# A change to a kernel

A Trainium2 kernel in raw Bass. Each change is traced through the code before it is run; then its result is given, and at the end why.

## The inputs

From the reference program:

~~~python
kernel_name = 'mk_adaln_ffn_d1_seqx_r8_59e4d1'
~~~

The reference program's inputs, by name, type and shape:

~~~text
x: float32 [16, 128, 256]
cond_2048: float32 [16, 256]
L0_cond_ada_w: float32 [256, 1536]
L0_cond_ada_b: float32 [1536]
L0_cond_qkv_w: float32 [256, 6144]
L0_cond_qkv_b: float32 [6144]
L0_cond_out_w: float32 [2048, 256]
L0_cond_out_b: float32 [256]
L0_cond_ffn_w1: float32 [256, 1024]
L0_cond_ffn_b1: float32 [1024]
L0_cond_ffn_w2: float32 [1024, 256]
L0_cond_ffn_b2: float32 [256]
L0_ffn_attn_norm_w: float32 [256]
L0_ffn_q_w: float32 [2048, 256]
L0_ffn_k_w: float32 [512, 256]
L0_ffn_v_w: float32 [512, 256]
L0_ffn_o_w: float32 [256, 2048]
L0_ffn_q_norm_w: float32 [128]
L0_ffn_k_norm_w: float32 [128]
L0_ffn_ffn_norm_w: float32 [256]
L0_ffn_gate_w: float32 [8, 256]
L0_ffn_wg: float32 [8, 176, 256]
L0_ffn_wu: float32 [8, 176, 256]
L0_ffn_wd: float32 [8, 256, 176]
~~~

## The kernel

This version passes the check below. Parts that the changes do not touch are left out, as marked.

~~~python
import concourse.bass as bass
from concourse import mybir
from contextlib import ExitStack
F32 = mybir.dt.float32
F32R = mybir.dt.float32r
BF16 = mybir.dt.bfloat16
I32 = mybir.dt.int32
U32 = mybir.dt.uint32
ALU = mybir.AluOpType
ACT = mybir.ActivationFunctionType
X = mybir.AxisListType.X
B, T, D = 16, 128, 256
P = 128
KD = D // P
GB = 4
NG = B // GB
GT = GB * T
H, DH = 16, 128
# ... lines 19 to 21 left out
NF = F1 // P
E, I = 8, 176
IC = I // 2
# ... lines 25 to 37 left out
KB = 1024
def program(nc, ins, out):
    ctx = ExitStack()
    with ctx:
        place = {}
        cursor = [16512]
        def sb(name, shape, dtype=F32, at=None):
            size = 2 if dtype is BF16 else 4
            for n in shape[1:]:
                size *= n
            size = -(-size // 32) * 32
            if at is None:
                at = cursor[0]
                cursor[0] += size
            place[name] = (at, at + size)
            return nc.alloc_sbuf_tensor_at(name, shape, dtype, offset=at)
        def sem(name):
            return ctx.enter_context(nc.semaphore(name))
        xres = sb("xres", [P, B, D])
        act_t = sb("act_t", [P, KD, B * T])
        cur_hi = sb("cur_hi", [P, KD, GT], F32R)
        cur_lo = sb("cur_lo", [P, KD, GT], F32R)
        gate = sb("gate", [P, GB, D])
        xn = sb("xn", [P, GB, D], at=place["gate"][0])
# ... lines 62 to 79 left out
        W = cursor[0]
# ... lines 81 to 114 left out
        ffn_in = [(cur_hi, cur_lo), (odd_hi, odd_lo)]
# ... lines 116 to 133 left out
        k_t = sb("k_t", [P, 2, HKV * T], at=W2 + 20 * KB)
        v2 = sb("v2", [P, 2, HKV * DH], at=W2 + 24 * KB)
        p2 = sb("p2", [P, 2, REP, T], at=W2 + 32 * KB)
        pt2 = sb("pt2", [P, REP * T], at=W2 + 36 * KB)
        o2_hi = sb("o2_hi", [P, REP * T], F32R, at=W2 + 40 * KB)
        o2_lo = sb("o2_lo", [P, REP * T], F32R, at=W2 + 42 * KB)
        cos_sin = sb("cos_sin", [P, 2, DH], at=W2 + 44 * KB)
        mask = sb("mask", [P, REP * T], BF16, at=W2 + 45 * KB)
        ident_b = sb("ident_b", [P, P], BF16, at=W2 + 46 * KB)
        mask_f = sb("mask_f", [P, T], at=W2 + 46 * KB + 256)
        small = W2 + 46 * KB + 768
        q_ms = sb("q_ms", [P, 2, REP], at=small)
        q_ve = sb("q_ve", [P, 2, REP], at=small + 32)
        rq = sb("rq", [P, 4, REP], at=small + 64)
        k_ms = sb("k_ms", [P, HKV], at=small + 128)
        k_ve = sb("k_ve", [P, HKV], at=small + 160)
        rk = sb("rk", [P, HKV], at=small + 192)
# ... lines 151 to 159 stand in the diff
        w_row = sb("w_row", [P, D], at=W + 24 * KB)
        code_i = sb("code_i", [P, GB + 1], I32, at=W + 25 * KB)
        code = sb("code", [P, GB + 1], at=W + 25 * KB + 32)
        low = sb("low", [P, GB, E - 1], at=W + 25 * KB + 64)
        etile = sb("etile", [P, NT], at=W + 25 * KB + 256)
        goal = sb("goal", [P, 12], U32, at=W + 25 * KB + 512)
        e16 = sb("e16", [P, E], at=W + 25 * KB + 576)
        first = sb("first", [P, 3 * E], at=W + 25 * KB + 608)
        more = sb("more", [P, 2 * E], at=W + 25 * KB + 704)
        ends = sb("ends", [P, 2 * E], at=W + 25 * KB + 768)
        skip = sb("skip", [P, 2 * E], at=W + 25 * KB + 832)
        total = sb("total", [P, E], at=W + 25 * KB + 896)
        full = sb("full", [P, E], at=W + 25 * KB + 928)
        rows = sb("rows", [P, GB, DW], at=place["gate"][0])
        tri_f = sb("tri_f", [P, P], at=W + 26 * KB)
        tri = sb("tri", [P, P], BF16, at=W + 26 * KB + 512)
        ones = sb("ones", [P, P], BF16, at=W + 26 * KB + 768)
        iota_i = sb("iota_i", [P, 32], I32, at=W + 27 * KB)
        iota = sb("iota", [P, 32], at=W + 27 * KB + 128)
        before = sb("before", [P, E, E], at=W + 27 * KB + 256)
# ... lines 180 to 189 left out
        index = sb("index", [P, 2, B], U32, at=W + 31 * KB + 640)
        weight = sb("weight", [P, 2, B], at=W + 31 * KB + 768)
        tile_f = sb("tile_f", [P, K2], at=W + 31 * KB + 896)
        tile_e = sb("tile_e", [P, NT], I32, at=W + 27 * KB + 768)
        e_base = sb("e_base", [P, E], at=W + 30 * KB + 896)
        acc = sb("acc", [P, E], at=W + 30 * KB + 928)
        base_i = sb("base_i", [P, NT], I32, at=W + 26 * KB)
        base_f = sb("base_f", [P, K2], at=W + 26 * KB + 192)
        quot = sb("quot", [P, K2], at=W + 26 * KB + 288)
        over = sb("over", [P, K2], at=W + 26 * KB + 384)
        match = sb("match", [P, 2, BA, E], at=place["gt"][0])
        passed = [sb(f"passed{p}", [P, k, n], at=a) for p, (k, n, a) in enumerate((
            (K0, E - 1, place["gt"][0]), (K1, E - 1, place["gt"][0]), (K2, 2 * E - 1, early)))]
        ahead = [sb(f"ahead{p}", [P, k, n], at=a) for p, (k, n, a) in enumerate((
            (K0, E - 1, place["eq"][0]), (K1, E - 1, place["eq"][0]), (K2, 2 * E - 1, early + 2 * KB)))]
        above = sb("above", [P, E, B], at=place["gt"][0])
# ... lines 206 to 213 stand in the diff
        eo = sb("eo", [P, NO, D], at=W2 + 4 * KB)
        got_t = sb("got_t", [P, B, 2, D], at=W + 80 * KB)
        x0 = sb("x0", [P, B, D], at=W2 + 16 * KB)
        bank = [ctx.enter_context(nc.psum_tensor(f"bank{i}", [P, 512], F32)) for i in range(8)]
        xs_dram = nc.dram_tensor("token_scratch", (ROWS, DW), F32).ap()
        y_dram = nc.dram_tensor("expert_scratch", (B * 2 * T, D), F32).ap()
        gates_dram = nc.dram_tensor("gates_scratch", (B, 2, D), F32).ap()
        d_x = [sem(f"d_x{g}") for g in range(NG)]
        d_first, d_small = sem("d_first"), sem("d_small")
        d_ada1, d_ada2, d_bg = sem("d_ada1"), sem("d_ada2"), sem("d_bg")
        d_ring = [sem(f"d_ring{c}") for c in range(H // 2)]
        d_pair0 = sem("d_pair0")
        PAIR = 48
        RING0 = (PAIR - 16, PAIR, PAIR, PAIR)
        d_scratch = sem("d_scratch")
        d_gate = sem("d_gate")
        d_wq, d_wkv, d_oproj, d_rope = sem("d_wq"), sem("d_wkv"), sem("d_oproj"), sem("d_rope")
        d_w3 = [sem(f"d_w3{k}") for k in range(KD)]
        d_wd, d_router = sem("d_wd"), sem("d_router")
        d_send = [sem(f"d_send{c}") for c in range(3)]
        SENT = 16 * 2 * GB
        d_eo = [sem(f"d_eo{s}") for s in range(6)]
        d_w1, d_w2 = sem("d_w1"), sem("d_w2")
        got_at = [(d_w1, 16), (d_w2, 16), (d_wq, 16), (d_wkv, 16), (d_oproj, 16), (d_ada1, 16), (d_ada2, 16), (d_rope, 32),
                  (d_first, 48), (d_gate, 16 * 2 * NG), (d_router, 32), (d_wd, 16)] + [(d, PAIR) for d in d_ring[4:8]]
        d_out = sem("d_out")
        consts, ada_p, ada_s, bq_s = sem("consts"), sem("ada_p"), sem("ada_s"), sem("bq_s")
        w_hi1, w_lo1 = sem("w_hi1"), sem("w_lo1")
        w_lo1p = sem("w_lo1p")
        def lo1(c, i):
            return (w_lo1p, 3 * c + i + 1) if c < 2 else (w_lo1, 3 * (c - 2) + i + 1)
        w_hi2, w_lo2 = sem("w_hi2"), sem("w_lo2")
        n_bn, n_st, n_ve, n_rs, n_xn, n_tp, n_ev = (
            sem(f"n_{x}") for x in ("bn", "st", "ve", "rs", "xn", "tp", "ev"))
        n_m2 = sem("n_m2")
        c_hi, c_lo = sem("c_hi"), sem("c_lo")
        a_qp, a_kp, a_vp, a_sp, a_tp, a_pvp, a_op = (
            sem(f"a_{x}") for x in ("qp", "kp", "vp", "sp", "tp", "pvp", "op"))
        a_q, a_k, a_v, a_mx, a_ex, a_ri, a_pn, a_pt, a_oh, a_ol = (
            sem(f"a_{x}") for x in ("q", "k", "v", "mx", "ex", "ri", "pn", "pt", "oh", "ol"))
        r_gb, r_b, r_mul, r_x = sem("r_gb"), sem("r_b"), sem("r_mul"), sem("r_x")
        f_up, f_dp, f_g, f_h, f_l = (sem(f"f_{x}") for x in ("up", "dp", "g", "h", "l"))
        w_ohi3, w_olo3 = sem("w_ohi3"), sem("w_olo3")
        w_hi3, w_lo3, g_tab = sem("w_hi3"), sem("w_lo3"), sem("g_tab")
        g_kp, g_vp, g_qp, g_tp, g_qtp, g_op, g_pvp, g_ktp, g_sp = (
            sem(f"g_{x}") for x in ("kp", "vp", "qp", "tp", "qtp", "op", "pvp", "ktp", "sp"))
        g_ex, g_ksq, g_sq, g_ph, g_vh, g_qt, g_oh, g_kt = (
            sem(f"g_{x}") for x in ("ex", "ksq", "sq", "ph", "vh", "qt", "oh", "kt"))
        g_x, g_mx, g_nb, g_kb, g_qb, g_ks, g_kr, g_ss, g_ri, g_ol = (
# ... lines 263 to 275 stand in the diff
        S_PLACE0 = (0, GS, 2 * GS + L0, 3 * GS + L0 + L1)
        S_PLACE = [s + GS for s in S_PLACE0]
        S_LIST = (S_PLACE[1] + L0, S_PLACE[2] + L1, S_PLACE[3] + L2)
        S_WEIGHT, S_WEIGHT1 = S_LIST[2] + 3, S_LIST[2] + 6
        sent = [(d_send[0], SENT), (d_send[0], 2 * SENT), (d_send[1], SENT), (d_send[2], SENT)]
        block = ctx.enter_context(nc.Block())
        class NormJob:
            def __init__(self, n, g, kind, part):
                self.n, self.g, self.kind, self.part = n, g, kind, part
        def background_norm(g, h, first):
            if first and 3 <= h < 3 + 4 * (NG - 1):
                return NormJob(1 + (h - 3) // 4, 1 + (h - 3) // 4, 0, (h - 3) % 4)
            if not first and 3 <= h < 7:
                return NormJob(NG + g - 1, g - 1, 1, h - 3)
            return None
        class Step:
# ... lines 292 to 295 left out
            def new(self):
                return self.u < 4 * GB
            def live(self, k):
                return self.had(k) and self.u - k < 4 * GB
            def had(self, k):
                return self.u >= k or not self.first
        DRAIN = range(4 * GB, 4 * GB + 6)
        TILES = 2
        FIRST = len(DRAIN) - TILES
        def attention2(step, expert=None):
            for u in range(4 * GB):
                step(Step(0, u, True))
            for g in range(1, NG):
                for u in range(4 * GB):
                    step(Step(g, u, False))
            for u in DRAIN:
# ... lines 312 to 319 stand in the diff
            if i == 0:
                return [w[:, hs].rearrange("p h c k d -> p (h c k d)") for w in (wqk_lo, wqk_raw, wqk_hi)]
            if i == 1:
                return [w[:, :, cs] for w in (wv_lo, wv_raw, wv_hi)]
            return [w[:, hs] for w in (wo_lo, wo_raw, wo_hi)]
        def span(t, k, g, b0=0, nb=GB):
            return t[:, k, bass.ds((g * GB + b0) * T, nb * T)]
        def split_products(hi_l, lo_l, hi_r, lo_r):
            return ((hi_l, hi_r), (hi_l, lo_r), (lo_l, hi_r))
        @block.sync
        def _(sp):
            def load_x(g):
                sp.dma_start(xres[:, g * GB:(g + 1) * GB, :],
                             ins["x"][g * GB:(g + 1) * GB].rearrange("b t d -> t b d")).then_inc(d_x[g], 16)
            def load_pair(c):
                hs, cs = slice(2 * c, 2 * c + 2), slice(2 * DH * c, 2 * DH * (c + 1))
                sp.dma_start(wqk_raw[:, hs], ins["wqk"][:, hs]).then_inc(d_ring[c] if c else d_pair0, 16)
                sp.dma_start(wv_raw[:, :, cs], ins["wv"][:, :, cs]).then_inc(d_ring[c], 16)
                sp.dma_start(wo_raw[:, hs], ins["wo"][:, hs]).then_inc(d_ring[c], 16)
            load_x(0)
            sp.dma_start(cond_t[:], ins["cond_t"]).then_inc(d_first, 16)
            sp.dma_start(ada_bt[:], ins["ada_bt"]).then_inc(d_first, 16)
            sp.dma_start(bqkv[:], ins["bqkv"]).then_inc(d_first, 16)
            load_pair(0)
            load_pair(1)
            sp.dma_start(ada_w[:, :, 2 * D:], ins["ada_w"][:, :, 2 * D:]).then_inc(d_ada2, 16)
            sp.dma_start(ada_bg[:], ins["ada_bg"]).then_inc(d_bg, 16)
# ... lines 347 to 349 left out
            sp.dma_start(b1[:], ins["b1"]).then_inc(d_small, 16)
            sp.dma_start(norm_w[:], ins["norm_w"]).then_inc(d_small, 16)
            sp.dma_start(obias[:], ins["out_b"].partition_broadcast(P)).then_inc(d_small, 16)
# ... lines 353 to 359 left out
            for g in range(1, NG):
                sp.wait_ge(n_tp, 2 * (NG + g))
                sp.dma_start(gate[:], gates_dram[bass.ds(g * GB, GB), 0, :].partition_broadcast(P)).then_inc(d_gate, 16)
            sp.wait_ge(a_kp, 3 * H + 8)
            sp.dma_start(w1_raw[:], ins["w1"]).then_inc(d_w1, 16)
            sp.dma_start(w2_raw[:], ins["w2"]).then_inc(d_w2, 16)
            sp.wait_ge(a_vp, NG * H)
            sp.dma_start(wkv_raw[:], ins["wkv"]).then_inc(d_wkv, 16)
            sp.dma_start(wq_raw[:], ins["wq"]).then_inc(d_wq, 16)
            sp.wait_ge(a_op, NG * H)
            sp.dma_start(wo2_raw[:], ins["wo2"]).then_inc(d_oproj, 16)
            sp.dma_start(rope[:], ins["qk_norm"].partition_broadcast(P)).then_inc(d_rope, 16)
            sp.dma_start(cos_sin[:], ins["cos_sin"]).then_inc(d_rope, 16)
            sp.wait_ge(r_b, BIASED)
            sp.dma_start(obias[:], ins["b2"].partition_broadcast(P)).then_inc(d_small, 16)
            sp.wait_ge(n_tp, 2 * (2 * NG))
            sp.dma_start(gate[:], gates_dram[0:GB, 1, :].partition_broadcast(P)).then_inc(d_gate, 16)
            for g in range(1, NG):
                sp.wait_ge(n_tp, 2 * (2 * NG + g))
# ... lines 379 to 392 stand in the diff
                    sp.wait_ge(s_v, S_LIST[0])
                    sp.wait_ge(*sent[1])
                if i == T1:
                    sp.wait_ge(s_v, S_LIST[1])
                    sp.wait_ge(*sent[2])
                if i == T2:
                    sp.wait_ge(s_v, S_LIST[2])
                    sp.wait_ge(*sent[3])
                if i >= NX:
                    sp.wait_ge(e_xp, i - NX + 1)
                    sp.wait_ge(s_goal, i - NX + 1)
                at = sp.value_load(base_i[0:1, i:i + 1], min_val=0, max_val=ROWS - P)
                sp.dma_start(xs[:, i % NX], xs_dram[bass.ds(at, P)]).then_inc(d_ring[i % NX], 16)
            def load_result(b):
                if b == 0:
                    sp.wait_ge(g_op, NG * 4 * GB)
# ... lines 409 to 417 left out
            def load_input(g):
# ... lines 419 to 421 left out
                sp.dma_start(x0[:, g * GB:(g + 1) * GB],
                             ins["x"][g * GB:(g + 1) * GB].rearrange("b t d -> t b d")).then_inc(d_x[g], 16)
# ... lines 424 to 427 left out
            sp.dma_start(wd[:], ins["wd"]).then_inc(d_wd, 16)
# ... lines 429 to 442 left out
        def _(pool):
# ... lines 444 to 461 left out
            for c, i in ((c, i) for c in range(2) for i in range(3)):
                lo, raw, hi = pair_part(c, i)
# ... lines 464 to 466 left out
                nc.gpsimd.tensor_tensor(lo, raw, hi.bitcast(F32), ALU.subtract).then_inc(w_lo1p, 1)
            def sequence_bias(g, b):
# ... lines 469 to 473 left out
                xs = xres[:, bass.ds(g * GB + b, 1), :].rearrange("p a d -> p (a d)")
# ... lines 475 to 492 left out
            def attention1(g, first):
                for h in range(H):
# ... lines 495 to 504 left out
                    if g == NG - 1 and h == 12:
                        pool.wait_ge(w_hi2, 1)
                        nc.gpsimd.tensor_tensor(w1_lo[:, 0:NF // 2], w1_raw[:, 0:NF // 2],
                                                w1_hi[:, 0:NF // 2].bitcast(F32), ALU.subtract).then_inc(w_lo2, 1)
# ... lines 509 to 522 left out
            def send(r, j):
# ... lines 524 to 528 left out
                nc.gpsimd.indirect_dma_start(
                    out=xs_dram, out_offset=bass.IndirectOffsetOnAxis(ap=index[:, k, r * GB + b:r * GB + b + 1], axis=0),
# ... lines 531 to 546 left out
            def step(s):
# ... lines 548 to 567 left out
                                            ALU.mult).then_inc(g_pn, 1)
                if s.new():
                    pool.wait_ge(g_ss, n + 1)
                    if s.had(2):
                        pool.wait_ge(g_rq, n - 1)
                    nc.gpsimd.tensor_tensor(q_ve[:, s.u % 2], q_ms[:, s.u % 2], eps[:, 0:REP], ALU.add).then_inc(g_qv, 1)
                    pool.wait_ge(g_qv, n + 1)
                    if s.had(4):
                        pool.wait_ge(g_ex, n - 3)
                    nc.gpsimd.tensor_tensor(rq[:, s.u % 4], q_ve[:, s.u % 2], neg_half[:, 0:REP], ALU.pow).then_inc(g_rq, 1)
                if new_seq and not (s.first and s.u in (0, 4)):
                    keys_power()
                if s.first and s.u == 1:
                    gated_bias(NG - 1)
                if s.first and s.u == 2:
                    add_bias(NG - 1)
                if s.first and s.u == 9:
# ... lines 585 to 595 stand in the diff
                    for j in range(2):
                        send(NG - 2, j)
                if s.u == 4 * GB + 2:
                    for j in range(2, 5):
                        send(NG - 2, j)
                if s.u == 4 * GB + 3:
                    for j in range(5, 8):
                        send(NG - 2, j)
                if s.u == 4 * GB + 5:
                    norm(4 * NG - 1, True)
            def deliver(i):
                pool.wait_ge(e_o, i + 1)
                pool.wait_ge(s_goal, i + 1)
                nc.gpsimd.indirect_dma_start(
                    out=y_dram, out_offset=bass.IndirectOffsetOnAxis(ap=goal[:, i % 12:i % 12 + 1], axis=0),
                    in_=eo[:, i % NO], in_offset=None, bounds_check=2 * T * B - 1, oob_is_err=False).then_inc(d_eo[i % NO], 16)
            def add_input(g):
# ... lines 613 to 631 left out
        def _(act):
# ... lines 633 to 635 left out
            def cur_ahead(g, k):
                act.wait_ge(n_ev, 2 * (NG + g + 2))
                nc.scalar.activation(ffn_in[(g + 1) % 2][0][:, k], act_t[:, k, bass.ds((g + 1) % NG * GT, GT)],
                                     ACT.Copy).then_inc(c_hi, 1)
            def cur(c, g):
                for k in range(KD):
                    nc.scalar.activation(cur_hi[:, k], act_t[:, k, bass.ds(g * GT, GT)], ACT.Copy).then_inc(c_hi, 1)
            def split_pair(c):
# ... lines 644 to 652 left out
                nc.scalar.activation(wqk_hi[:, hs], wqk_raw[:, hs], ACT.Copy).then_inc(w_hi1, 1)
                if c == 0:
# ... lines 655 to 661 left out
                    for k in range(KD):
                        nc.scalar.activation(cur_hi[:, k], act_t[:, k, 0:GT], ACT.Copy).then_inc(c_hi, 1)
                    act.wait_ge(d_ring[0], PAIR - 16)
                nc.scalar.activation(wv_hi[:, :, cs], wv_raw[:, :, cs], ACT.Copy).then_inc(w_hi1, 1)
                nc.scalar.activation(wo_hi[:, hs], wo_raw[:, hs], ACT.Copy).then_inc(w_hi1, 1)
            nc.scalar.dma_start(ada_w[:, :, 0:2 * D], ins["ada_w"][:, :, 0:2 * D]).then_inc(d_ada1, 16)
            act.wait_ge(d_first, 48)
            nc.scalar.activation(bqkv[:, 0], bqkv[:, 0], ACT.Copy, scale=SCALE).then_inc(bq_s, 1)
# ... lines 670 to 684 left out
            def attention1(g, first):
                for h in range(H):
# ... lines 687 to 705 left out
                    nc.scalar.activation(v1[:, h // 2 % 2, h % 2 * 2:h % 2 * 2 + 2],
                                         bank[2][:].rearrange("p (b d) -> p b d", b=2), ACT.Copy).then_inc(a_v, 1)
# ... lines 708 to 711 left out
            def split2(weights, half):
                hi, raw, d = ((w1_hi, w1_raw, d_w1), (w2_hi, w2_raw, d_w2))[weights]
# ... lines 714 to 716 left out
                nc.scalar.activation(hi[:, fs], raw[:, fs], ACT.Copy).then_inc(w_hi2, 1)
# ... lines 718 to 722 left out
            def split3(c):
                act.wait_ge(d_wkv, 16)
                nc.scalar.activation(wkv_hi[:, :, bass.ds(c * 256, 256)], wkv_raw[:, :, bass.ds(c * 256, 256)],
                                     ACT.Copy).then_inc(w_hi3, 1)
                act.wait_ge(d_wq, 16)
                nc.scalar.activation(wq_hi[:, :, bass.ds(c * 512, 512)], wq_raw[:, :, bass.ds(c * 512, 512)],
                                     ACT.Copy).then_inc(w_hi3, 1)
            def split_out(c):
                act.wait_ge(d_oproj, 16)
                nc.scalar.activation(wo2_hi[:, bass.ds(c * 4, 4)], wo2_raw[:, bass.ds(c * 4, 4)],
                                     ACT.Copy).then_inc(w_ohi3, 1)
# ... lines 734 to 741 left out
            def h_round(m, f, first):
# ... lines 743 to 745 left out
                nc.scalar.activation(h_hi[:, f % 2], hf[:, f % 2], ACT.Copy).then_inc(f_h, 1)
# ... lines 747 to 773 left out
            def step(s):
# ... lines 775 to 805 left out
                if s.live(5):
# ... lines 807 to 809 left out
                    nc.scalar.activation(o2_hi[:], bank[6][:], ACT.Copy).then_inc(g_oh, 1)
                if s.live(1):
# ... lines 812 to 814 left out
                    nc.scalar.activation(q_t[:, (s.u - 1) % 2], bank[4][:], ACT.Copy).then_inc(g_qt, 1)
                if s.live(4):
                    act.wait_ge(g_tp, n - 3)
                    if s.had(5):
                        act.wait_ge(g_pvp, n - 4)
                    nc.scalar.activation(pt2[:], bank[5][:], ACT.Copy).then_inc(g_ph, 1)
                if new_seq:
                    act.wait_ge(g_vp, s.seq + 1)
                    if s.first and s.u == 4:
                        act.wait_ge(r_b, BIASED + NG)
                    if s.had(8):
                        act.wait_ge(g_pvp, 4 * (s.seq - 1))
                    nc.scalar.activation(v2[:, s.b % 2], bank[2][:], ACT.Copy).then_inc(g_vh, 1)
                if s.new() and s.kv == 1:
                    act.wait_ge(g_ktp, s.seq + 1)
                    if s.had(8):
                        act.wait_ge(g_sp, 4 * (s.seq - 1))
# ... lines 832 to 853 stand in the diff
                    act.wait_ge(e_h, i - 1)
                nc.scalar.activation(sg[:, i % 2], bank[1 + i % 2][:, 0:I], ACT.Silu).then_inc(e_sg, 1)
            def h_out(i):
                act.wait_ge(e_hp, i + 1)
                if i >= 2:
                    act.wait_ge(e_dp, i - 1)
                nc.scalar.activation(ht[:, i % 2], bank[3][0:IC, 0:D], ACT.Copy).then_inc(e_hh, 1)
            def expert_out(i):
                act.wait_ge(e_dp, i + 1)
                if i == 0:
                    act.wait_ge(g_qr, NG * 4 * GB)
                    act.wait_ge(g_ss, NG * 4 * GB)
                if i >= NO:
                    act.wait_ge(d_eo[i % NO], 16 * (i // NO))
                nc.scalar.activation(eo[:, i % NO], bank[4 + i % 2][:, 0:D], ACT.Copy).then_inc(e_o, 1)
            def row_half(n, k, src):
                act.wait_ge(n_tp, 2 * n + k + 1)
                nc.scalar.activation(h_t[:, k], src[:], ACT.Copy).then_inc(n_ev, 1)
            def expert(i):
# ... lines 873 to 879 stand in the diff
                    gate_silu(i - 1)
                if i == 7 - TILES:
                    load_table(ACT.Exp)
                if 0 <= i - 2 < NT:
                    h_out(i - 2)
                if 0 <= i - 3 < NT:
                    expert_out(i - 3)
            attention2(step)
            for i in range(FIRST, NT + 3):
                expert(i)
        @block.vector
        def _(dve):
            def norm_stats(g):
                for b in range(GB):
                    last = nc.vector.bn_stats(bn[:, b], xres[:, bass.ds(g * GB + b, 1), :].rearrange("p a d -> p (a d)"))
                last.then_inc(n_bn, 1)
# ... lines 896 to 899 left out
            def norm_apply(n, g):
                dve.wait_ge(n_rs, n + 1)
                for b in range(GB):
                    last = nc.vector.tensor_scalar(xn[:, b], xres[:, bass.ds(g * GB + b, 1), :].rearrange("p a d -> p (a d)"),
                                                   mv[:, b, 0:1], rstd[:, b:b + 1], ALU.subtract, ALU.mult)
                last.then_inc(n_xn, 1)
            def norm_apply_rms(n, g):
                dve.wait_ge(n_rs, n + 1)
                for b in range(GB):
                    last = nc.vector.tensor_scalar(xn[:, b], xres[:, bass.ds(g * GB + b, 1), :].rearrange("p a d -> p (a d)"),
                                                   rstd[:, b:b + 1], None, ALU.mult)
                last.then_inc(n_xn, 1)
            def norm_rows(n, g):
                dve.wait_ge(n_rs, n + 1)
                dve.wait_ge(d_router, 32)
                for b in range(GB):
                    last = nc.vector.scalar_tensor_tensor(
                        out=rows[:, b, 0:D], in0=xres[:, bass.ds(g * GB + b, 1), :].rearrange("p a d -> p (a d)"),
# ... lines 918 to 926 left out
            def norm_ada(n, g, k, kind, src):
                dve.wait_ge(n_tp, 2 * n + k + 1)
                for b in range(GB):
                    last = nc.vector.tensor_scalar(span(act_t, k, g, b, 1), src[:, b * T:(b + 1) * T],
                                                   ada_t[:, 2 * kind + 1, k, bass.ds(g * GB + b, 1)],
                                                   ada_t[:, 2 * kind, k, bass.ds(g * GB + b, 1)], ALU.mult, ALU.add)
                last.then_inc(n_ev, 1)
            def routing_part(r, part, src=None):
                p = probs[:]
                wide = [P, GB, E]
                if part == 0:
# ... lines 938 to 941 left out
                    nc.vector.tensor_tensor(p, lg, r4[:, 0].unsqueeze(2).broadcast_to(wide), ALU.subtract).then_inc(t_v0, 1)
# ... lines 943 to 977 left out
                if part == 4:
# ... lines 979 to 988 left out
                    nc.vector.tensor_tensor(comb[:, bass.ds(r * GB, GB), :], p, r4[:, 1].unsqueeze(2).broadcast_to(wide),
                                            ALU.mult).then_inc(t_cb, 1)
            def place_rows(r, part):
# ... lines 992 to 1012 left out
                inc(nc.vector.tensor_tensor(tw[:, 0], tw[:, 0], tw[:, 1], ALU.subtract))
# ... lines 1014 to 1021 left out
            def list_steps(p):
# ... lines 1023 to 1044 left out
                def counted():
# ... lines 1046 to 1052 left out
                    inc(nc.vector.tensor_tensor(extra, whole, used, ALU.subtract))
# ... lines 1054 to 1070 left out
                def experts():
# ... lines 1072 to 1082 left out
                    inc(nc.vector.tensor_tensor(end[:, 0:m - 1], used[:, 1:m], whole[:, 0:m - 1], ALU.subtract))
# ... lines 1084 to 1123 left out
            def cur_rest_ahead(g, k):
                hi, lo = ffn_in[(g + 1) % 2]
                dve.wait_ge(c_hi, KD * (NG + g + 1) + k + 1)
                nc.vector.tensor_tensor(lo[:, k], act_t[:, k, bass.ds((g + 1) % NG * GT, GT)], hi[:, k].bitcast(F32),
                                        ALU.subtract).then_inc(c_lo, 1)
            def cur_rest(c, g):
                for k in range(KD):
                    dve.wait_ge(c_hi, KD * c + k + 1)
                    nc.vector.tensor_tensor(cur_lo[:, k], act_t[:, k, bass.ds(g * GT, GT)], cur_hi[:, k].bitcast(F32),
                                            ALU.subtract).then_inc(c_lo, 1)
# ... lines 1134 to 1140 left out
            def residual_add(r, g):
                if r >= NG:
                    dve.wait_ge(r_b, BIASED + r - NG + 1)
                for j in range(2):
                    xs = xres[:, bass.ds(g * GB + 2 * j, 2), :]
# ... lines 1146 to 1153 left out
            def split_part(c, i):
                lo, raw, hi = pair_part(c, i)
                dve.wait_ge(w_hi1, 3 * c + i + 1)
                nc.vector.tensor_tensor(lo, raw, hi.bitcast(F32), ALU.subtract).then_inc(w_lo1, 1)
# ... lines 1158 to 1179 left out
            def o_lo(n, h):
                dve.wait_ge(a_oh, n + 1)
                nc.vector.scalar_tensor_tensor(out=o1_lo[:, h % 2], in0=bank[5][:], scalar=bqkv[:, 2, h:h + 1],
                                               in1=o1_hi[:, h % 2].bitcast(F32), op0=ALU.add,
                                               op1=ALU.subtract).then_inc(a_ol, 1)
# ... lines 1185 to 1235 left out
            def split2(weights, half):
                lo, raw, hi = ((w1_lo, w1_raw, w1_hi), (w2_lo, w2_raw, w2_hi))[weights]
# ... lines 1238 to 1240 left out
                nc.vector.tensor_tensor(lo[:, fs], raw[:, fs], hi[:, fs].bitcast(F32), ALU.subtract).then_inc(w_lo2, 1)
# ... lines 1242 to 1244 left out
            def split3(c):
                for i, (lo, hi, raw, w) in enumerate(((wkv_lo, wkv_hi, wkv_raw, 256), (wq_lo, wq_hi, wq_raw, 512))):
                    cols = bass.ds(c * w, w)
                    dve.wait_ge(w_hi3, 2 * c + i + 1)
                    nc.vector.tensor_tensor(lo[:, :, cols], raw[:, :, cols], hi[:, :, cols].bitcast(F32),
                                            ALU.subtract).then_inc(w_lo3, 1)
            def split_out(c):
                tiles = bass.ds(c * 4, 4)
                dve.wait_ge(w_ohi3, c + 1)
                nc.vector.tensor_tensor(wo2_lo[:, tiles], wo2_raw[:, tiles], wo2_hi[:, tiles].bitcast(F32),
                                        ALU.subtract).then_inc(w_olo3, 1)
# ... lines 1256 to 1262 left out
            def h_rest(m, f, first):
# ... lines 1264 to 1268 left out
                nc.vector.tensor_tensor(h_lo[:, f % 2], hf[:, f % 2], h_hi[:, f % 2].bitcast(F32),
                                        ALU.subtract).then_inc(f_l, 1)
# ... lines 1271 to 1339 left out
            def step(s):
# ... lines 1341 to 1415 left out
                if s.live(5):
                    dve.wait_ge(g_oh, n - 4)
                    nc.vector.tensor_tensor(o2_lo[:], bank[6][:], o2_hi[:].bitcast(F32), ALU.subtract).then_inc(g_ol, 1)
                if s.first and s.u == 5:
                    split_out(NG - 1)
                if s.kv == 1 and s.had(9):
                    dve.wait_ge(g_op, 4 * (s.seq - 1))
                    xs = xres[:, bass.ds(s.seq - 2, 1), :].rearrange("p a d -> p (a d)")
# ... lines 1424 to 1430 left out
                        norm_rows(prev, done)
                if s.u == 10:
                    for k in range(KD):
                        if s.first:
                            norm_weight(prev, done, k, 0, bank[1 + k])
                        else:
                            rows_turned(prev, done, k, bank[1 + k])
                if s.u == 11 and not s.first:
                    routing_part(s.g - 1, 0, bank[2])
                if 12 <= s.u <= 14 and not s.first:
                    routing_part(s.g - 1, s.u - 11)
                if s.u == 15 and not s.first:
                    routing_part(s.g - 1, 4)
                if s.u == 15 and not s.first:
                    place_rows(s.g - 1, 0)
                if s.u == 0 and s.g >= 2:
# ... lines 1447 to 1457 stand in the diff
                    dve.wait_ge(n_bn, 4 * NG)
                    norm_sums()
                if s.u == 4 * GB + 2:
                    list1[0]()
                if s.u >= DRAIN[TILES]:
                    expert(s.u - DRAIN[TILES])
                if s.u == 4 * GB + 3:
                    list1[1]()
                    list1[2]()
                if s.u == 4 * GB + 4:
                    list1[3]()
                    list1[4]()
                if s.u == 4 * GB + 4:
# ... lines 1471 to 1482 stand in the diff
                    dve.wait_ge(s_v, S_LIST[(0, T1, T2).index(i)])
                nc.vector.scalar_tensor_tensor(out=goal[:, i % 12:i % 12 + 1], in0=xs[:, c, D:D + 1], scalar=etile[:, i:i + 1],
                                               in1=xs[:, c, D + 1:DW], op0=ALU.not_equal, op1=ALU.add).then_inc(s_goal, 1)
            def hidden(i):
                dve.wait_ge(e_sg, i + 1)
                if i >= 2:
                    dve.wait_ge(e_hp, i - 1)
                nc.vector.tensor_tensor(h3[:, i % 2], sg[:, i % 2], bank[1 + i % 2][:, I:2 * I],
                                        ALU.mult).then_inc(e_h, 1)
            def result(b):
                xb = xres[:, b]
                dve.wait_ge(r_in, b // GB + 1)
                dve.wait_ge(s_v, S_WEIGHT if b < BA else S_WEIGHT1)
                dve.wait_ge(got_at[b][0], got_at[b][1] + 16)
                nc.vector.scalar_tensor_tensor(out=xb, in0=got_t[:, b, 0], scalar=weight[:, 0, b:b + 1], in1=xb,
                                               op0=ALU.mult, op1=ALU.add).then_inc(m_y, 1)
                dve.wait_ge(m_y, 2 * b + 1)
                nc.vector.scalar_tensor_tensor(out=xb, in0=got_t[:, b, 1], scalar=weight[:, 1, b:b + 1], in1=xb,
                                               op0=ALU.mult, op1=ALU.add).then_inc(m_y, 1)
            last_norm = 4 * NG - 1
            def expert(i):
                if i == 7 - TILES:
                    rows_turned(last_norm, NG - 1, 0, bank[6])
                if i == 8 - TILES:
                    routing_part(NG - 1, 0, bank[6])
                if i == 9 - TILES:
                    place_rows(NG - 1, 0)
# ... lines 1510 to 1516 stand in the diff
                    norm_rows(last_norm, NG - 1)
                if i == 8 - TILES:
                    routing_part(NG - 1, 1)
                    routing_part(NG - 1, 2)
                    routing_part(NG - 1, 3)
                if 0 <= i - 1 < NT:
                    hidden(i - 1)
                if i == 10 - TILES:
                    list2[0]()
                    list2[1]()
                if i == 11 - TILES:
                    list2[2]()
                if i == 12 - TILES:
                    list2[3]()
                    list2[4]()
                if i == 13 - TILES:
# ... lines 1533 to 1544 left out
        def _(pe):
# ... lines 1546 to 1573 left out
            def project(dst, h, c, new=None):
                for k in range(KD):
                    input_tile(new, k)
                    for i, (l, r) in enumerate(split_products(wqk_hi[:, h, c, k], wqk_lo[:, h, c, k],
                                                              cur_hi[:, k], cur_lo[:, k])):
# ... lines 1579 to 1606 left out
            def down(banks, lhs_hi, lhs_lo, rhs_hi, rhs_lo, first, last_one):
                for b in range(GB):
                    bs = slice(b * T, (b + 1) * T)
                    for i, (l, r) in enumerate(split_products(lhs_hi[:, bs], lhs_lo[:, bs], rhs_hi, rhs_lo)):
# ... lines 1611 to 1618 left out
            def attention1(g, first):
                for h in range(H):
# ... lines 1621 to 1632 left out
                    def pair_values(j):
                        bs = slice((h % 2 * 2 + j) * T, (h % 2 * 2 + j + 1) * T)
                        for k in range(KD):
                            for i, (l, r) in enumerate(split_products(cur_hi[:, k, bs], cur_lo[:, k, bs],
# ... lines 1637 to 1663 left out
                    if first and h == 1:
                        pe.wait_ge(d_ada2, 16)
                        ada_columns(((2, 3), (3, 4)))
                        for i, c in enumerate((2, 5)):
# ... lines 1668 to 1687 left out
            def ffn_up(m, f, first, new=None):
                hi, lo = ffn_in[m // NF % 2]
                if f >= 2 or not first:
                    pe.wait_ge(f_g, m - 1)
                for k in range(KD):
                    input_tile(new, k)
                    for i, (l, r) in enumerate(split_products(w1_hi[:, f, k], w1_lo[:, f, k], hi[:, k], lo[:, k])):
# ... lines 1695 to 1740 left out
            def token_product(dst, seq, w_hi, w_lo, cols, new=None):
                bs = slice(seq * T, (seq + 1) * T)
                for k in range(KD):
                    input_tile(new, k)
                    for i, (l, r) in enumerate(split_products(cur_hi[:, k, bs], cur_lo[:, k, bs],
# ... lines 1746 to 1766 left out
            def step(s):
# ... lines 1768 to 1782 left out
                def output_product():
# ... lines 1784 to 1791 left out
                    for j in range(REP):
                        js = slice(j * T, (j + 1) * T)
                        for i, (l, r) in enumerate(split_products(o2_hi[:, js], o2_lo[:, js],
# ... lines 1795 to 1808 left out
                def weighted_values():
# ... lines 1810 to 1818 left out
                    ks = slice(kv * DH, (kv + 1) * DH)
                    pe.matmul(bank[6][:], v2[:, slot, ks], pt2[:], start=True, stop=True).then_inc(g_pvp, 1)
# ... lines 1821 to 1872 left out
                    pe.wait_ge(g_qt, n - 1)
                    pe.wait_ge(g_kt, s.g * GB + (s.u - 2) // HKV + 1)
                    if s.had(3):
                        pe.wait_ge(g_ex, n - 2)
                    pe.matmul(bank[3][:], ident_b[:], mask[:], start=True, stop=False, skip_group_check=True)
                    for j in range(REP):
                        js = slice(j * T, (j + 1) * T)
                        last = pe.matmul(bank[3][:, js], q_t[:, s.u % 2, js], k_t[:, slot, kv * T:(kv + 1) * T],
                                         start=False, stop=(j == REP - 1), skip_group_check=True)
                    last.then_inc(g_sp, 1)
                if s.u == 15 and not s.first:
                    pe.wait_ge(g_vh, GB * (s.g + 1))
                    ranks(s.g - 1, bank[2])
            def tile_turned(i):
                pe.wait_ge(d_ring[i % NX], RING0[i % NX] + 16 * (i // NX + 1))
                if i == 0:
# ... lines 1889 to 1895 stand in the diff
                last.then_inc(e_xp, 1)
            def tile_expert(i):
                if i in (0, T1, T2):
                    pe.wait_ge(s_v, S_LIST[(0, T1, T2).index(i)])
# ... lines 1900 to 1919 stand in the diff
                if i == 0:
                    pe.wait_ge(g_ex, NG * 4 * GB)
                else:
                    pe.wait_ge(e_hh, i)
                for c in range(2):
                    last = pe.transpose(bank[3][0:IC, c * P:(c + 1) * P],
                                        h3[:, i % 2, c * IC:(c + 1) * IC], ident[:])
                last.then_inc(e_hp, 1)
            def expert_down(i, e):
                if i == 0:
                    pe.wait_ge(d_wd, 16)
                    pe.wait_ge(g_qt, NG * 4 * GB)
                if i == 1:
                    pe.wait_ge(g_ph, NG * 4 * GB)
                pe.wait_ge(e_hh, i + 1)
                if i >= 2:
                    pe.wait_ge(e_o, i - 1)
                for c in range(2):
                    last = pe.matmul(bank[4 + i % 2][:, 0:D], ht[:, i % 2, c * P:(c + 1) * P],
                                     wd[:, bass.ds(e, 1), c].rearrange("p a n -> p (a n)"), start=(c == 0), stop=(c == 1))
                last.then_inc(e_dp, 1)
# ... lines 1941 to 1965 left out
def layout(a):
# ... lines 1967 to 1973 left out
    w3 = np.concatenate([a["L0_ffn_wg"], a["L0_ffn_wu"]], 1)
    qkv = a["L0_cond_qkv_w"].reshape(KD, P, 3, H, DH)
    return {
# ... lines 1977 to 1996 left out
        "w3": w3.transpose(2, 0, 1).reshape(KD, P, E, 2 * I),
# ... lines 1998 to 2015 left out
~~~

## The check

Each version is built for the chip and then run in the instruction-level simulator with its race detector on. The run must end, and the outputs must be finite and agree with the reference within bounds. A version can fail by a data race, a semaphore race, a deadlock, NaN or inf, wrong values, a read of memory that it has not written, or a refusal by the build. The simulator fills memory that was never written with NaN and refuses most reads of bytes that still belong to an earlier tile.

## Change 1, to the kernel above

~~~diff
--- before.py
+++ after.py
@@ -151,9 +151,7 @@
         nb = sb("nb", [P, 2, REP], at=small + 224)
         probs = sb("probs", [P, GB, E], at=W2 + 47 * KB)
         early = place["act_t"][0]
-        w3_hi = [sb("w3_hi0", [P, E, 2 * I], F32R, at=W), sb("w3_hi1", [P, E, 2 * I], F32R, at=W + 64 * KB)]
-        w3_lo = [sb("w3_lo0", [P, E, 2 * I], F32R, at=W + 11 * KB), sb("w3_lo1", [P, E, 2 * I], F32R, at=early + 4 * KB)]
-        w3_raw = [sb("w3_raw0", [P, E, 2 * I], at=W + 11 * KB), sb("w3_raw1", [P, E, 2 * I], at=early + 4 * KB)]
+        w3 = [sb("w3_0", [P, E, 2 * I], at=W + 11 * KB), sb("w3_1", [P, E, 2 * I], at=early + 4 * KB)]
         wd = sb("wd", [IC, E, 2, D], at=W + 48 * KB)
         h_t = sb("h_t", [P, KD, GT], at=early)
         empty = sb("empty", [P, DW], at=W + 22 * KB)
@@ -206,8 +204,7 @@
         prefix = sb("prefix", [P, 2, E, E], at=place["eq"][0])
         NX, NO = 4, 6
         xs = sb("xs", [P, NX, DW], at=W + 75 * KB)
-        xt_hi = sb("xt_hi", [P, 2, KD * P], F32R, at=place["cur_hi"][0])
-        xt_lo = sb("xt_lo", [P, 2, KD * P], F32R, at=place["cur_hi"][0] + 2 * KB)
+        xt = sb("xt", [P, 2, KD * P], at=place["cur_hi"][0])
         ht = sb("ht", [IC, 2, 2 * P], at=place["cur_lo"][0])
         sg = sb("sg", [P, 2, I], at=W2 + 10 * KB + 64)
         h3 = sb("h3", [P, 2, I], at=W2 + 13 * KB + 64)
@@ -263,13 +260,12 @@
             sem(f"g_{x}") for x in ("x", "mx", "nb", "kb", "qb", "ks", "kr", "ss", "ri", "ol"))
         g_ka, g_rk, g_kv, g_qr, g_rq, g_qv, g_pn = (
             sem(f"g_{x}") for x in ("ka", "rk", "kv", "qr", "rq", "qv", "pn"))
-        w_hi4, w_lo4 = sem("w_hi4"), sem("w_lo4")
-        e_xp, e_xh, e_xl, e_gu, e_sg, e_h, e_hp, e_hh, e_dp, e_o = (
-            sem(f"e_{x}") for x in ("xp", "xh", "xl", "gu", "sg", "h", "hp", "hh", "dp", "o"))
+        e_xp, e_xh, e_gu, e_sg, e_h, e_hp, e_hh, e_dp, e_o = (
+            sem(f"e_{x}") for x in ("xp", "xh", "gu", "sg", "h", "hp", "hh", "dp", "o"))
         t_lg, t_ex, t_v0, t_v, t_cb = (
             sem(f"t_{x}") for x in ("lg", "ex", "v0", "v", "cb"))
         s_rank, s_v = sem("s_rank"), sem("s_v")
-        w_lo4p, s_goal = sem("w_lo4p"), sem("s_goal")
+        s_goal = sem("s_goal")
         r_in, m_y = sem("r_in"), sem("m_y")
         RV = 11
         GS, L0, L1, L2 = 7, 18, 21, 18
@@ -312,8 +308,6 @@
                 step(Step(NG - 1, u, False))
                 if expert and u >= DRAIN[TILES]:
                     expert(u - DRAIN[TILES])
-        W3_STEP = 5
-        W31_STEP = 13
         BIASED = GB * NG
         def pair_part(c, i):
             hs, cs = slice(2 * c, 2 * c + 2), slice(2 * DH * c, 2 * DH * (c + 1))
@@ -379,14 +373,14 @@
                 sp.dma_start(gate[:], gates_dram[bass.ds(g * GB, GB), 1, :].partition_broadcast(P)).then_inc(d_gate, 16)
             sp.wait_ge(f_up, NG * NF)
             sp.wait_ge(f_dp, NG * NF)
-            sp.dma_start(w3_raw[0][:], ins["w3"][0]).then_inc(d_w3[0], 16)
+            sp.dma_start(w3[0][:], ins["w3"][0]).then_inc(d_w3[0], 16)
             sp.dma_start(rw[:], ins["rw"]).then_inc(d_router, 16)
             sp.dma_start(w_row[:], ins["w_row"].partition_broadcast(P)).then_inc(d_router, 16)
             sp.wait_ge(g_tab, 11)
             sp.dma_start(xs_dram.rearrange("(j p) d -> p j d", p=P),
                          empty[:].unsqueeze(1).broadcast_to([P, ROWS // P, DW])).then_inc(d_scratch, 16)
             sp.wait_ge(c_lo, KD * 3 * NG)
-            sp.dma_start(w3_raw[1][:], ins["w3"][1]).then_inc(d_w3[1], 16)
+            sp.dma_start(w3[1][:], ins["w3"][1]).then_inc(d_w3[1], 16)
             def load_tile(i):
                 if i == 0:
                     sp.wait_ge(g_vp, B)
@@ -585,11 +579,6 @@
                     experts_constants()
                 if s.u == 8:
                     norm(3 * NG + s.g - 1, True)
-                if s.g == NG - 1 and W31_STEP <= s.u < W31_STEP + 4:
-                    for t in (2 * (s.u - W31_STEP), 2 * (s.u - W31_STEP) + 1):
-                        pool.wait_ge(w_hi4, E + t + 1)
-                        nc.gpsimd.tensor_tensor(w3_lo[1][:, t], w3_raw[1][:, t], w3_hi[1][:, t].bitcast(F32),
-                                                ALU.subtract).then_inc(w_lo4p, 1)
                 if s.g >= 2 and 1 <= s.u <= 8:
                     send(s.g - 2, s.u - 1)
                 if s.u == 4 * GB + 1:
@@ -832,22 +821,15 @@
                     nc.scalar.activation(k_t[:, s.b % 2], bank[1][:], ACT.Copy).then_inc(g_kt, 1)
                 if s.first and s.u == 3:
                     split_out(NG - 1)
-                if s.first and W3_STEP <= s.u < W3_STEP + E:
-                    act.wait_ge(d_w3[0], 16)
-                    nc.scalar.activation(w3_hi[0][:, s.u - W3_STEP], w3_raw[0][:, s.u - W3_STEP], ACT.Copy).then_inc(w_hi4, 1)
-                if s.g == NG - 1 and W31_STEP <= s.u < W31_STEP + 4:
-                    act.wait_ge(d_w3[1], 16)
-                    for t in (2 * (s.u - W31_STEP), 2 * (s.u - W31_STEP) + 1):
-                        nc.scalar.activation(w3_hi[1][:, t], w3_raw[1][:, t], ACT.Copy).then_inc(w_hi4, 1)
                 if s.u == 4 * GB + 2:
                     load_table(ACT.Silu)
                 if s.u >= DRAIN[TILES]:
                     expert(s.u - DRAIN[TILES])
-            def x_hi(i):
+            def x_out(i):
                 act.wait_ge(e_xp, i + 1)
                 if i >= 2:
                     act.wait_ge(e_gu, i - 1)
-                nc.scalar.activation(xt_hi[:, i % 2], bank[0][:, 0:D], ACT.Copy).then_inc(e_xh, 1)
+                nc.scalar.activation(xt[:, i % 2], bank[0][:, 0:D], ACT.Copy).then_inc(e_xh, 1)
             def gate_silu(i):
                 act.wait_ge(e_gu, i + 1)
                 if i >= 2:
@@ -873,7 +855,7 @@
                 if i == 7 - TILES:
                     row_half(4 * NG - 1, 1, bank[7])
                 if i < NT:
-                    x_hi(i)
+                    x_out(i)
                 if i == 8 - TILES:
                     router_exp(NG - 1)
                 if 0 <= i - 1 < NT:
@@ -1447,11 +1429,6 @@
                     place_rows(s.g - 2, 1)
                 if s.g == NG - 1 and 1 <= s.u <= 5:
                     list0[s.u - 1]()
-                if s.first and W3_STEP <= s.u < W3_STEP + E:
-                    t = s.u - W3_STEP
-                    dve.wait_ge(w_hi4, t + 1)
-                    nc.vector.tensor_tensor(w3_lo[0][:, t], w3_raw[0][:, t], w3_hi[0][:, t].bitcast(F32),
-                                            ALU.subtract).then_inc(w_lo4, 1)
                 if s.u == 4 * GB + 5:
                     dve.wait_ge(g_x, B)
                     nc.vector.bn_stats(bn[:, GB - 1], xres[:, B - 1]).then_inc(n_bn, 1)
@@ -1471,12 +1448,6 @@
                     dve.wait_ge(g_x, B - 1)
                     for b in range(GB - 1):
                         nc.vector.bn_stats(bn[:, b], xres[:, BA + b])
-            def x_lo(i):
-                dve.wait_ge(e_xh, i + 1)
-                if i >= 2:
-                    dve.wait_ge(e_gu, i - 1)
-                nc.vector.tensor_tensor(xt_lo[:, i % 2], bank[0][:, 0:D],
-                                        xt_hi[:, i % 2].bitcast(F32), ALU.subtract).then_inc(e_xl, 1)
             def goals(i):
                 c = i % NX
                 if i in (0, T1, T2):
@@ -1510,7 +1481,6 @@
                     place_rows(NG - 1, 1)
                     routing_part(NG - 1, 4)
                 if i < NT:
-                    x_lo(i)
                     goals(i)
                 if i == 6 - TILES:
                     dve.wait_ge(*sent[2])
@@ -1889,7 +1859,7 @@
                     pe.wait_ge(g_qb, NG * 4 * GB)
                     pe.wait_ge(g_sq, NG * 4 * GB)
                 else:
-                    pe.wait_ge(e_xl, i)
+                    pe.wait_ge(e_xh, i)
                 for k in range(KD):
                     last = pe.transpose(bank[0][:, k * P:(k + 1) * P],
                                         xs[:, i % NX, k * P:(k + 1) * P], ident[:])
@@ -1900,20 +1870,18 @@
                 return pe.value_load(tile_e[0:1, i:i + 1], min_val=0, max_val=E - 1)
             def gate_up(i, e):
                 if i == 0:
-                    pe.wait_ge(w_lo4, E)
-                    pe.wait_ge(w_lo4p, E)
+                    pe.wait_ge(d_w3[0], 16)
+                    pe.wait_ge(d_w3[1], 16)
                     pe.wait_ge(g_kt, B)
                 if i == 1:
                     pe.wait_ge(s_v, S_PLACE0[NG - 2] + 1)
-                pe.wait_ge(e_xl, i + 1)
+                pe.wait_ge(e_xh, i + 1)
                 if i >= 2:
                     pe.wait_ge(e_h, i - 1)
                 ks = [slice(k * P, (k + 1) * P) for k in range(KD)]
                 for k in range(KD):
-                    hi, lo = (w[k][:, bass.ds(e, 1), :].rearrange("p a n -> p (a n)") for w in (w3_hi, w3_lo))
-                    for j, (l, r) in enumerate(split_products(xt_hi[:, i % 2, ks[k]], xt_lo[:, i % 2, ks[k]], hi, lo)):
-                        last = pe.matmul(bank[1 + i % 2][:, 0:2 * I], l, r, start=(k == 0 and j == 0),
-                                         stop=(k == KD - 1 and j == 2))
+                    last = pe.matmul(bank[1 + i % 2][:, 0:2 * I], xt[:, i % 2, ks[k]],
+                                     w3[k][:, bass.ds(e, 1), :].rearrange("p a n -> p (a n)"), start=(k == 0), stop=(k == KD - 1))
                 last.then_inc(e_gu, 1)
             def hidden_turned(i):
                 pe.wait_ge(e_h, i + 1)
~~~

### Trace

1. Hunks, in the diff's order.
 - `w3_hi/w3_lo/w3_raw` become `w3[0]` at W+11KB and `w3[1]` at early+4KB, in F32.
 - `xt_hi/xt_lo` become `xt` [P,2,256] F32 at `cur_hi`.
 - Semaphores `w_hi4`, `w_lo4`, `e_xl` and `w_lo4p` go.
 - `W3_STEP` and `W31_STEP` go.
 - The two SP loads now target `w3[k]`.
 - Pool loses the `w3_lo[1]` subtract with its `w_hi4` wait.
 - ACT loses the `w3_hi` copies with their `d_w3` waits; `x_hi` becomes `x_out`, writing `xt`.
 - DVE loses the `w3_lo[0]` subtract with its `w_hi4` wait.
 - DVE loses `x_lo(i)` with its waits on `e_xh` and `e_gu`, and its call in `expert`.
 - PE `tile_turned` waits `e_xh` i.
 - PE `gate_up` waits `d_w3[0..1]` and `e_xh` i+1, and runs two F32 matmuls instead of six.

2. Layout. One `w3` tile is 8·352·4 = 11264 bytes, which is 11 KiB. `w3[0]` covers W+11KB to W+22KB, the old raw range, ending where `empty` starts. `w3[1]` covers early+4KB to early+15KB, the old raw range; `h_t` is 2·512·4 = 4 KiB and ends at early+4KB. `xt` is 2·256·4 = 2 KiB, the old `xt_hi` range. No tensor reaches new bytes.

3. Who writes `w3` before PE reads it? SP issues `sp.dma_start(w3[0][:], ins["w3"][0]).then_inc(d_w3[0], 16)` and the like for `w3[1]`. PE waits `pe.wait_ge(d_w3[0], 16)` and `pe.wait_ge(d_w3[1], 16)`. The DMA page of the Trainium skill says that the full 16 means all data landed. Each semaphore carries one DMA of the printed ones, so the new wait closes the read directly.

4. Are the matmul operands legal? Stationary is `xt[:, i % 2, ks[k]]`, [128,128] F32; moving is `w3[k][:, ds(e,1), :]` as [128,352] F32; output is `bank[1 + i % 2][:, 0:352]`, 1408 bytes, within one 2 KiB bank. Flags: k=0 gives start, k=1 gives stop. The kept `expert_down` has the same F32 form with a run-time `bass.ds(e, 1)`. Both operands are F32 rather than an F32/F32R mix. Values: plain F32 replaces a three-term split, so no precision is given up by construction.

5. `bank[0]` reuse. PE transposes tile i into `bank[0]`; ACT reads it after `act.wait_ge(e_xp, i + 1)` and increments `e_xh`. Tile 1 waits `e_xh` ≥ 1, tile 5 waits ≥ 5. The only other reader, `x_lo`, is removed, so `e_xh` suffices.

6. `xt` reuse. For i=2, ACT writes slot 0 after `act.wait_ge(e_gu, i - 1)`, that is `e_gu` ≥ 1, which is tile 0's last matmul. For i=0, no `e_gu` wait stands, but `e_xp` 1 comes from a PE transpose behind the attention matmuls that read `cur_hi`; matmuls complete in program order. PE's read waits `e_xh` i+1. Ordered.

7. `gate_up` formerly also got order from `w_lo4p` and `w_lo4`. Banks 1 and 2 were read by DVE in `rows_turned(prev, done, k, bank[1 + k])` at u=10 of the last group. For i=0 `tile_expert` makes PE wait `s_v` ≥ S_LIST[0], counted by later DVE list work; for i=1 there is the `s_v` wait on S_PLACE0[NG-2]+1. `k_t`'s copy from bank 1 is covered by `g_kt`, B. These still hold.

8. Now the DVE side, where `x_lo(i)` is gone from in front of `goals(i)`. What does `goals(i)` read? `in0=xs[:, c, D:D + 1]` and `in1=xs[:, c, D + 1:DW]`, with c = i % NX. The writer is SP: `sp.dma_start(xs[:, i % NX], xs_dram[bass.ds(at, P)]).then_inc(d_ring[i % NX], 16)`. Who makes DVE wait for that DMA?
 - Old chain: DMA, then `d_ring`, waited by PE in `tile_turned`; transpose increments `e_xp` to i+1; ACT waits it and increments `e_xh` to i+1; `x_lo(i)` begins `dve.wait_ge(e_xh, i + 1)`, then `goals(i)` follows on DVE's queue.
 - New `goals` body: `c = i % NX`, then `if i in (0, T1, T2):` with `dve.wait_ge(s_v, S_LIST[...])`, then the read. All its lines are printed. `s_v` counts placement work, not the tile load. Nothing waits `d_ring`, `e_xp` or `e_xh`.

9. Does some other DVE wait ahead of `goals(i)` carry it? Trip i=0: at u = 4·GB+2 DVE runs `list1[0]()`, then `expert(0)`, where `goals(0)` waits `s_v` ≥ S_LIST[0]. SP's own `load_tile(0)` waits the same S_LIST[0] plus `sent[1]` before it even issues the DMA. So the load becomes issuable at the same count that releases the reader, and the load takes on the order of 2 µs by the DMA page. The read is met first.
 Trip i=5: `expert(5)` calls `goals(5)` before `hidden(4)`. The latest wait in the queue is from `expert(4)`: `hidden(3)`, `dve.wait_ge(e_sg, 4)`, implying tile 3's chain, so tile 3's load. Tile 5's load into slot 1 is not implied. For the last tiles too, `hidden(i-2)` does not cover tile i.

10. The reverse direction: SP waits `s_goal` i−NX+1 and `e_xp` before refilling a slot, so a write after a read is ordered. The missing edge is write before read alone. Slots 0 to 3 at first use hold bytes at W+75KB from earlier tensors, later slots hold tile i−4, so the goals would also be wrong; `goal` feeds the indirect scatter. That consequence comes after the unordered pair.

11. Was goal-slot reuse also leaning on `x_lo`? `goals(i)` rewrites slot i%12, read by `deliver(i-12)`. `hidden(i-2)` implies ACT passed `expert_out(i-5)` with `d_eo[(i-5)%6]` ≥ 16·((i−5)//6), that is deliver(i−11) landed. Its wait on the one queue of GpSimd covers slot i−12 well enough through the earlier `expert_out(i-6)`, which demands deliver(i−12). This closes.

12. Deadlock? Removed increments `e_xl`, `w_lo4`, `w_lo4p` and `w_hi4` have no printed waiter left; the renamed call `x_out(i)` matches its definition. No cycle is added.

13. Weighing. The storage, matmul and bank changes hold. The certain fault is `goals(i)` on DVE reading `xs` while SP's load of that slot is unordered with it, at tile 0 on every schedule. Stale or NaN content and wrong scatter targets are secondary. The forecast is that the race detector reports `xs` between the tile DMA and the vector read.

Verdict before the run: it fails with a data race (chance of passing: 4 in 100).

### Result

The version failed with a data race.

~~~text
RaceCondition: Single-core race (core 0)
READ(xs_195) without proper synchronization with prior op WRITE(xs_195) that updates d_ring0 to 48, but this READ only waited on d_ring0 >= 32. The prior op is SDMA packets on HWDGE queue of SP (qSPDynamicHW) engines 0,1,2,3,4,5,6,7,8,9,10,11,12,13,14,15 (#58 on engine 0).
Prior Instruction I-298 :  SP DMACopy out=[dt.float32@xs_195_set:[[1032, 128], [1, 258]], R64[SP_bcreg0_lo:SP_bcreg0_hi]] in=[dt.float32@token_scratch_set:R[SP_tmp_296][[258, 128], [1, 258]], R64[SP_bcreg0_lo:SP_bcreg0_hi]] queue=qSPDynamicHW mode=Copy oob_is_err=True cce_op=AluOpType.bypass single_packet=False ant_dge_precooked=True  update:S[d_ring0]+=16
Current Instruction I-8326 : DVE TensorScalarPtr wait:S[s_v]>=32 out=[dt.uint32@goal_151_set:[[12, 128], [1, 1]]] in=[dt.float32@xs_195_set+256:[[1032, 128], [1, 1]], dt.float32@etile_150_set:[[39, 128], [1, 1]], dt.float32@xs_195_set+257:[[1032, 128], [1, 1]]] op0=AluOpType.not_equal reverse0=False op1=AluOpType.add reverse1=False apply_transpose=False is_tensor_scalar_addr=False is_scalar_tensor_tensor=True is_tensor_tensor_scan=False negate_second_output=False  update:S[s_goal]++1
~~~

## Trying a fix

Step 8 found this fault. The message's READ is the DVE operation in `goals(0)`, waiting `s_v` >= 32. Its WRITE is SP's tile-0 load, raising `d_ring0` to 48, whereas DVE's known count is 32, which is `RING0[0]`. Deleting `x_lo` removed the `e_xh` wait.

~~~diff
--- before.py
+++ after.py
@@ -1451,4 +1451,5 @@
             def goals(i):
                 c = i % NX
+                dve.wait_ge(e_xh, i + 1)
                 if i in (0, T1, T2):
                     dve.wait_ge(s_v, S_LIST[(0, T1, T2).index(i)])
~~~

`e_xh` at i + 1 follows ACT's copy, PE's transpose and the full `d_ring` count, so both `xs` operands have landed for every tile. The wait stands where `x_lo` had it, so no new cycle is likely. The remaining risk is order that PE formerly took from `e_xl`: `gate_up` no longer follows DVE's progress, and a region or bank guarded only in left-out lines could show a second race. Chance of passing: 80 in 100.

The patched version passed the check.

The run confirms that the `e_xh` wait closes the race and that nothing it hid fails in the simulator; it was not run on a chip. The patch cures the fault and keeps the whole change. It also holds the read behind ACT's copy, as before. The forecast's "`gate_up` no longer follows DVE's progress" is false: from tile 2 it waits `pe.wait_ge(e_h, i - 1)`, which DVE's `hidden` raises, and at tile 1 it waits `s_v`.

## Why change 1 failed

The deciding rule is the DMA page's in the Trainium skill: data has landed only at the full semaphore count, so a reader behind a wait that leads back to that count is safe, and `goals(0)` had no such wait. Before the change, the wait that opened `x_lo(i)` protected the later reads of `xs` on the same queue. A chip could be harmed: DVE could read stale columns and compute wrong scatter indices for `deliver`.

The trace in hindsight. Step 8 decided it: it listed what `x_lo` had carried and found no wait in `goals` that replaced it.

Step 7's "counted by later DVE list work" is false for the read of bank 1 at `s.u` 10: `S_LIST[0]` is 32, and `list0` brings `s_v` there at `s.u` 1 to 5 of the last group. `g_kt` at `B` covers ACT's last `k_t` copy out of bank 1, at `s.u` 13. What orders DVE's read at `s.u` 10 before PE's later writes to that bank stands in lines that are left out; the passing run reports no race there.

Step 9's "The latest wait in the queue is from `expert(4)`" is not established: 7 - `TILES` is 5, so `rows_turned(last_norm, NG - 1, 0, bank[6])` runs before `goals(5)`, and its body is left out. Tile 0 is unaffected. Races on later tiles were not run separately.

Step 9's "The read is met first" is false for this run: the message names the tile load as the prior op and the DVE read as the current one. DVE reaches `goals(0)` only at `s.u` 18, long after `list0`, so a shared `s_v` count does not show which comes first. The race needs only that no wait orders the two.

Step 11's count stands: `expert_out(i-6)` demands `deliver(i-12)`.

The patched version keeps the F32 products, `xt`, the `d_w3` waits and the bank order, so in the simulator the doubts of steps 2 to 7 and 12 are settled.

To carry over. When a block is deleted, list the waits it held and the semaphores it raised. Check each later instruction on the same engine queue, and each one on another engine that waited for the block, that reads or overwrites data ordered only through one of them, even where it touches a different buffer from the deleted block.
